# A change to a kernel

A Trainium2 kernel in raw Bass. Each change is traced through the code before it is run; then its result is given, and at the end why.

## The inputs

From the reference program:

~~~python
kernel_name = 'mk_gnn_preln_d1_gnn_r32_ac8a52'
~~~

The reference program's inputs, by name, type and shape:

~~~text
x: float32 [50000, 128]
src: int32 [25000]
dst: int32 [25000]
edge_type_8: int32 [25000]
L0_gnn_W1: float32 [8, 128, 128]
L0_gnn_root1: float32 [128, 128]
L0_gnn_b1: float32 [128]
L0_gnn_W2: float32 [8, 128, 128]
L0_gnn_root2: float32 [128, 128]
L0_gnn_b2: float32 [128]
L0_gnn_W3: float32 [8, 128, 128]
L0_gnn_root3: float32 [128, 128]
L0_gnn_b3: float32 [128]
L0_gnn_g1: float32 [128]
L0_gnn_beta1: float32 [128]
L0_gnn_g2: float32 [128]
L0_gnn_beta2: float32 [128]
L0_gnn_A1: float32 [128, 64]
L0_gnn_a1: float32 [64]
L0_gnn_A2: float32 [64, 1]
L0_gnn_a2: float32 [1]
L0_gnn_C1: float32 [256, 128]
L0_gnn_c1: float32 [128]
L0_gnn_C2: float32 [128, 128]
L0_gnn_c2: float32 [128]
~~~

## The kernel

This version passes the check below. Parts that the changes do not touch are left out, as marked.

~~~python
import concourse.bass as bass
from concourse import mybir
from contextlib import ExitStack
F32 = mybir.dt.float32
I32 = mybir.dt.int32
ALU = mybir.AluOpType
ACT = mybir.ActivationFunctionType
AX = mybir.AxisListType
P = 128
N = 50000
D = 128
E = 25000
R = 8
EPS = 1e-5
SLOPE = 0.1
EP = 125
ET = E // EP
CH = 8
NCH = 26
NT = CH * NCH
RP = NT // 2
SLOTS = NT * P
KEY = 1 << 16
assert EP * ET == E and SLOTS >= E + R * (P - 1) and N < KEY
T = 4
GROUP = P * T
FULL = N // GROUP
TAIL_P, TAIL_T = 112, 3
assert N - FULL * GROUP == TAIL_P * TAIL_T
NG = FULL + 1
GL = FULL // T
assert GL * T == FULL - 1
CONSTS = 21
OFF = 4
def done(n):
    return n + (OFF + 1)
def reuse(n, depth):
    return n + (OFF + 1 - depth)
class Chain:
    def __init__(self, eng, sem):
        self.eng, self.sem, self.n, self.i, self.per = eng, sem, 0, None, 0
    def mark(self, ins):
        ins.then_inc(self.sem, 1)
        self.n += 1
        return self.n
    def wait(self, n=None):
        n = self.n if n is None else n
        self.eng.wait_ge(self.sem, n if self.i is None else self.i * self.per + n)
    def enter(self, i, per, first=0):
        self.i, self.per, self.start = i, per, self.n
        self.first = first
        self.n -= first * per
    def leave(self, times):
        assert self.n + self.first * self.per - self.start == self.per, (self.n, self.start, self.per)
        self.n = self.start + self.per * times
        self.i = None
def gnn_program(nc, t, out):
    ctx = ExitStack()
    with ctx:
        def sb(name, shape, dt=F32):
            return ctx.enter_context(nc.sbuf_tensor(name, shape, dt))
        def pb(name, shape):
            return ctx.enter_context(nc.psum_tensor(name, shape, F32))
        def sem(name):
            return ctx.enter_context(nc.semaphore(name))
        nodes_a = nc.dram_tensor("nodes_a", (N + SLOTS, D), F32).ap()
        nodes_b = nc.dram_tensor("nodes_b", (N + SLOTS, D), F32).ap()
        records = nc.dram_tensor("records", (SLOTS + 2, 2), I32).ap()
        heads = nc.dram_tensor("heads", (RP, 2 * P), F32).ap()
        headkey = nc.dram_tensor("headkey", (RP, 2), F32).ap()
        hidden = nc.dram_tensor("hidden", (NG, P, GROUP), F32).ap()
        table = {1: nodes_a, 2: nodes_b, 3: nodes_a}
        ident = sb("ident", [P, P])
        iota = sb("iota", [P, P])
        ones = sb("ones", [P, P])
        before = sb("before", [P, P])
        W = {l: sb(f"W{l}_sb", [P, R * D]) for l in (1, 2, 3)}
# ... lines 78 to 90 left out
        M = sb("M", [P, NT, D])
        MF = M[:, :, :].rearrange("p j d -> p (j d)")
        G = sb("G", [P, 2 * CH, D])
        S = sb("S", [P, 2, CH, P])
        HT = sb("HT", [P, 2, T * P])
# ... lines 96 to 102 left out
        repA = sb("repA", [P, NT])
        invA = sb("invA", [P, NT])
        woff = sb("woff", [1, NT], I32)
        same = sb("same", [1, NT], I32)
        other = sb("other", [1, NT], I32)
        idx = sb("idx", [P, 2, CH], I32)
        stage = sb("stage", [P, 2, CH, D])
        fixS = sb("fixS", [RP, 2, 2, RP])
        fixto = sb("fixto", [RP, 2], I32)
        fixin = sb("fixin", [RP, 2 * P])
        fixrow = sb("fixrow", [RP, 2, D])
        X = sb("X", [P, T, GROUP])
        O = sb("O", [P, T, GROUP])
        hrow = sb("hrow", [P, 2, GROUP])
        hpre = sb("hpre", [P, 2, GROUP])
        hT = sb("hT", [P, 2, GROUP])
        hsum = sb("hsum", [P, NG])
        xst = sb("xst", [P, 2, T, 6])
        xmv = sb("xmv", [P, 2, T, 2])
        xr = sb("xr", [P, 2, T])
        xsd = sb("xsd", [P, 2, T])
        eps = sb("eps", [P, 1])
        hbar = sb("hbar", [P, 1])
        hbarw = sb("hbarw", [P, P])
        mean = sb("mean", [P, D])
        tmp = sb("tmp", [P, D])
        tmp2 = sb("tmp2", [P, D])
        var = sb("var", [P, D])
        scale = sb("scale", [P, D])
        shift = sb("shift", [P, D])
        scol = sb("scol", [P, 1])
        bcol = sb("bcol", [P, 1])
        gmax = sb("gmax", [P, NG])
        nbias = sb("nbias", [P, NG])
        esum = sb("esum", [P, NG])
        wsum = sb("wsum", [P, NG])
        small = sb("small", [P, 16])
        nrm = sb("nrm", [P, T, T])
        nr2 = sb("nr2", [P, T, T])
        nrm2 = sb("nrm2", [P, T, T])
        def part(p, first, size, dt=F32):
            ap = MF[0:p, first:first + size]
            return ap if dt == F32 else ap.bitcast(dt)
# ... lines 146 to 205 left out
        x_in = [sem(f"x_in{k}") for k in range(T)]
        o_ready = sem("o_ready")
        o_stored = [sem(f"o_stored{k}") for k in range(T)]
        hrow_ready = sem("hrow_ready")
        t_done = sem("t_done")
        pre_ready = sem("pre_ready")
        hT_ready = sem("hT_ready")
        root_done = sem("root_done")
        gath = [sem(f"gath{k}") for k in range(2)]
        g_ready = sem("g_ready")
        ln_ready = sem("ln_ready")
        s_ready = sem("s_ready")
        h_done = sem("h_done")
        h_out = sem("h_out")
# ... lines 220 to 230 left out
        mean_ready = sem("mean_ready")
        cen_ready = sem("cen_ready")
        sq_ready = sem("sq_ready")
        sq_used = sem("sq_used")
# ... lines 235 to 254 left out
        z_ready = sem("z_ready")
        s1_ready = sem("s1_ready")
        sc_done = sem("sc_done")
        q_done = sem("q_done")
        q_out = sem("q_out")
        max_ready = sem("max_ready")
        e_ready = sem("e_ready")
        w_done = sem("w_done")
        q_stored = [sem(f"q_stored{k}") for k in range(2)]
        pool_ready = sem("pool_ready")
        pool_done = sem("pool_done")
        qb_ready = sem("qb_ready")
        q_in = [sem(f"q_in{k}") for k in range(T)]
        f_pre = sem("f_pre")
        f_ready = sem("f_ready")
        f_done = sem("f_done")
        fin_ready = sem("fin_ready")
        nrm_ready = sem("nrm_ready")
        pool_chain = sem("pool_chain")
        act_chain = sem("act_chain")
        dve_chain = sem("dve_chain")
        xv_ready = sem("xv_ready")
        xs_ready = sem("xs_ready")
        lnv_ready = sem("lnv_ready")
        lns_ready = sem("lns_ready")
        var_ready = sem("var_ready")
        sd_ready = sem("sd_ready")
        nsd_ready = sem("nsd_ready")
        passed = sem("passed")
        seen = sem("seen")
        def rows(tab, g, tail=False):
            if tail:
                return tab[FULL * GROUP:N, :].rearrange("(p t) d -> p (t d)", t=TAIL_T)
            return tab[bass.ds(g * GROUP, GROUP), :].rearrange("(p t) d -> p (t d)", t=T)
        def inner(ap, tail):
            return ap[0:TAIL_P, 0:TAIL_T * D] if tail else ap
        def cols(ap, tail):
            ap = ap.rearrange("f (t n) -> f t n", t=T)
            return ap[:, 0:TAIL_T, 0:TAIL_P] if tail else ap
        def four(ap):
            return ap.rearrange("p (t d) -> p t d", t=T)
        def rep4(ap):
            return ap[:, :].unsqueeze(1).to_broadcast([P, T, D])
        PASS = {"root1": 0, "stat1": 1, "root2": 2, "stat2": 3, "root3": 4, "pool": 5, "last": 6}
        USES = [len(range(k, NG, T)) for k in range(T)]
        def x_value(name, g, k):
            return (PASS[name] * USES[k]) * 16 + 16 + g[0] * 16
        READ = {"root1": (hrow_ready, 0), "stat1": (cen_ready, 0), "root2": (t_done, NG), "stat2": (cen_ready, NG),
                "root3": (t_done, 2 * NG), "pool": (t_done, 3 * NG), "last": (o_ready, 3 * NG)}
        ORDER = ["root1", "stat1", "root2", "stat2", "root3", "pool", "last"]
        def scat_base(l, k):
            return 16 * CH * ((13 if k == 0 else 12) + (l - 1) * (NCH // 2))
        def loop_group(i, k):
            return (i, k, i * T + k, False)
        LAST = [(GL, 0, GL * T, False), (GL, 1, FULL, True)]
        def QR(k):
            return G[:, T * k:T * k + T, :].rearrange("p a b -> p (a b)")
        def place(n, k):
            return MF[:, (T * n + k) * GROUP:(T * n + k + 1) * GROUP]
        def embT(k):
            return place(0, k)
        def EX(k):
            return place(1, k)
        def FIN(k):
            return place(2, k)
        def S1(k):
            return place(3, k)[0:D // 2, :]
        def X4(s):
            return place(4, s)
        block = ctx.enter_context(nc.Block())
        def o_value(name, g, k):
            n = {"root1": 0, "root2": 1, "root3": 2, "last": 3}[name]
            return (1 + n * USES[k]) * 16 + g[0] * 16
        ROOT = {"root1": 0, "root2": 1, "root3": 2, "last": 3}
        def pipeline(eng, stages, chain=None, per=0):
            lags = [lag for _, lag in stages]
            def step(n):
                for body, lag in stages:
                    g = n + lag
                    if 0 <= g < NG:
                        body((g // T, g % T, g, g == NG - 1))
            for n in range(-max(lags), T):
                step(n)
            with eng.Fori(1, GL - 1) as i:
                if chain:
                    chain.enter(i, per * T, first=1)
                for k in range(T):
                    for body, lag in stages:
                        di, dk = divmod(k + lag, T)
                        body((i + di, dk, i * T + (k + lag), False))
                if chain:
                    chain.leave(GL - 2)
            for n in range((GL - 1) * T, NG - min(lags)):
                step(n)
        @block.sync
        def _(sp):
# ... lines 351 to 353 left out
            for l in (1, 2, 3):
                consts.append((W[l][:, :].rearrange("i (r o) -> i r o", r=R), t[f"L0_gnn_W{l}"].rearrange("r i o -> i r o")))
                consts.append((root[l][:, :], t[f"L0_gnn_root{l}"]))
                consts.append((brow[l][:, :], t[f"L0_gnn_b{l}"].partition_broadcast(P)))
            for l in (1, 2):
                consts.append((grow[l][:, :], t[f"L0_gnn_g{l}"].partition_broadcast(P)))
                consts.append((betarow[l][:, :], t[f"L0_gnn_beta{l}"].partition_broadcast(P)))
            consts.append((A1[:, :], t["L0_gnn_A1"]))
            consts.append((a1[:, :], t["L0_gnn_a1"].rearrange("(p o) -> p o", o=1)))
            consts.append((A2[:, :], t["L0_gnn_A2"]))
            consts.append((a2[:, :], t["L0_gnn_a2"].partition_broadcast(P)))
            consts.append((C1[:, :, :], t["L0_gnn_C1"].rearrange("(h i) o -> i h o", h=2)))
            consts.append((c1[:, :], t["L0_gnn_c1"].rearrange("(p o) -> p o", o=1)))
            consts.append((C2[:, :], t["L0_gnn_C2"]))
            consts.append((c2row[:, :], t["L0_gnn_c2"].partition_broadcast(P)))
            assert len(consts) == CONSTS
            for a, b in consts:
# ... lines 371 to 373 left out
            sp.dma_start(records[SLOTS:SLOTS + 2, :].rearrange("(o s) two -> o (s two)", o=1), pad_i[0:1, 0:4]).then_inc(pads_in, 16)
            sp.wait_ge(spare0, 1)
            zr = SLOTS // T
            for k in range(T):
                for tab in ((nodes_a,), (nodes_b,))[k % 2]:
                    lo = N + (k // 2) * (SLOTS // 2)
                    sp.dma_start(tab[lo:lo + SLOTS // 2, :].rearrange("(p a t) d -> p a (t d)", p=P, t=T),
                                 O[:, k:k + 1, :].to_broadcast([P, SLOTS // 2 // P // T, GROUP])).then_inc(o_stored[k], 16)
            def load(name, tab, g):
                k = g[1]
                read, base = READ[name]
                sp.wait_ge(read, reuse(g[2] + base, T))
                sp.dma_start(inner(X[:, k, :], g[3]), rows(tab, g[2], g[3])).then_inc(x_in[k], 16)
            def store(name, tab, g):
                k = g[1]
                sp.wait_ge(o_ready, done(ROOT[name] * NG + g[2]))
                sp.dma_start(rows(tab, g[2], g[3]), inner(O[:, k, :], g[3])).then_inc(o_stored[k], 16)
            def start_pass(name):
                if name != "root1":
                    read, base = READ[ORDER[ORDER.index(name) - 1]]
                    sp.wait_ge(read, done(base + NG - 1))
            def node_pass(name, tab_in, tab_out, extra=None):
                start_pass(name)
                stages = [(lambda g: load(name, tab_in, g), 3)]
                if extra:
                    stages.append((extra, 3))
                if tab_out is not None:
                    stages.append((lambda g: store(name, tab_out, g), 0))
                pipeline(nc.sync, stages)
            node_pass("root1", t["x"], nodes_a)
            sp.wait_ge(scat[0], scat_base(1, 0))
            sp.wait_ge(scat[1], scat_base(1, 1))
            for k in range(3):
                sp.dma_start(rec3[k], records[k:k + SLOTS, :].rearrange("(q s) two -> q s two", s=L2)).then_inc(rec_in, 16)
            sp.wait_ge(hk_ready, 1)
            sp.dma_start(headkey, fk2[:, 0:2]).then_inc(hk_stored, 16)
            sp.wait_ge(hk_stored, 16)
            sp.dma_start(fkall, headkey.rearrange("q h -> (q h)").partition_broadcast(P)).then_inc(hk_in, 16)
            for l in (1, 2, 3):
                if l > 1:
                    node_pass(f"root{l}", table[l - 1], table[l])
                sp.wait_ge(m_out, done(2 * NCH * l - 1))
                sp.dma_start(heads.rearrange("(o q) s -> o q s", o=1), MF[0:1, :].rearrange("o (q s) -> o q s", s=2 * P)).then_inc(heads_out, 16)
                sp.wait_ge(heads_out, 16 * l)
                sp.dma_start(fixin[:, :], heads).then_inc(heads_in, 16)
                for k in range(2):
                    sp.wait_ge(scat[k], scat_base(l + 1, k))
                sp.wait_ge(fixed, 32 * l)
                if l < 3:
                    node_pass(f"stat{l}", table[l], None)
            def store_q(g):
                sp.wait_ge(q_out, done(g[2]))
                sp.dma_start(hidden[bass.ds(g[2], 1), :, :].rearrange("g f n -> (g f) n"), hpre[:, g[1] % 2, :]).then_inc(q_stored[g[1] % 2], 16)
            start_pass("pool")
            pipeline(nc.sync, [(lambda g: load("pool", nodes_a, g), 3), (store_q, 0)])
            sp.wait_ge(q_stored[0], 16 * (NG // 2))
            sp.wait_ge(q_stored[1], 16 * (NG // 2))
            def load_q(g):
                sp.wait_ge(f_pre, reuse(g[2], T))
                sp.dma_start(QR(g[1]), hidden[bass.ds(g[2], 1), :, :].rearrange("g f n -> (g f) n")).then_inc(q_in[g[1]], 16)
            sp.wait_ge(qb_ready, 1)
            node_pass("last", t["x"], out, extra=load_q)
            for k in range(T):
                sp.wait_ge(o_stored[k], (1 + 4 * USES[k]) * 16)
        @block.gpsimd
        def _(pool):
# ... lines 440 to 455 left out
            def sort_chunk(c, n, s):
                if c is not s:
                    pool.wait_ge(scat[s], n * (16 * CH))
                    pool.sem_inc(seen)
                ch.mark(nc.gpsimd.tensor_copy(idx[0:EP, s, :], posI[:, bass.ds(c * CH, CH)]))
                ch.mark(nc.gpsimd.tensor_copy(recst[:, s, :, :], recE[:, bass.ds(c * CH, CH), :]))
                ch.wait()
                pool.sem_inc(seen)
                for k in range(CH):
                    pool.indirect_dma_start(out=records[:, :], out_offset=bass.IndirectOffsetOnAxis(ap=idx[0:EP, s, k:k + 1], axis=0),
                                            in_=recst[:, s, k, :], in_offset=None).then_inc(scat[s], 16)
            NE = ET // CH
# ... lines 468 to 476 left out
            def gather_chunk(l, c, n, s, tab):
                pool.wait_ge(h_done, reuse(2 * NCH * (l - 1) + c * 2 + 1, 4))
                pool.sem_inc(seen)
                ch.mark(nc.gpsimd.tensor_copy(idx[:, s, :], srcA[:, bass.ds(c * CH, CH)]))
                ch.wait()
                pool.sem_inc(seen)
                for k in range(CH):
                    pool.indirect_dma_start(out=G[:, s * CH + k, :], out_offset=None, in_=tab[:, :],
                                            in_offset=bass.IndirectOffsetOnAxis(ap=idx[:, s, k:k + 1], axis=0)).then_inc(gath[s], 16)
            def scatter_chunk(l, c, n, s, tab):
                for k in range(CH):
                    pool.wait_ge(staged, done(NT * (l - 1) + c * CH + k))
                    pool.sem_inc(seen)
                    if k == 0:
                        ch.mark(nc.gpsimd.tensor_copy(idx[:, s, :], toA[:, bass.ds(c * CH, CH)]))
                        ch.wait()
                        pool.sem_inc(seen)
                    pool.indirect_dma_start(out=tab[:, :], out_offset=bass.IndirectOffsetOnAxis(ap=idx[:, s, k:k + 1], axis=0),
                                            in_=stage[:, s, k, :], in_offset=None, compute_op=ALU.add).then_inc(scat[s], 16)
# ... lines 496 to 500 left out
                    ch.leave(NCH // 2)
                for k in range(T):
                    pool.wait_ge(o_stored[k], (1 + l * USES[k]) * 16)
                for k in range(2):
                    pool.wait_ge(gath[k], 16 * CH * (NCH // 2) * l)
                with nc.gpsimd.Fori(0, NCH // 2) as i:
                    ch.enter(i, 2)
                    for s in range(2):
                        scatter_chunk(l, i * 2 + s, i, s, table[l])
                    ch.leave(NCH // 2)
                for k in range(2):
                    pool.wait_ge(scat[k], scat_base(l + 1, k))
                pool.wait_ge(fix_ready, l)
                for h in range(2):
                    pool.indirect_dma_start(out=table[l][:, :], out_offset=bass.IndirectOffsetOnAxis(ap=fixto[:, h:h + 1], axis=0),
                                            in_=fixrow[:, h, :], in_offset=None, compute_op=ALU.add).then_inc(fixed, 16)
                pool.wait_ge(fixed, 32 * l)
        @block.scalar
        def _(act):
            ch = Chain(act, act_chain)
            for s_ in (pre_ready, h_out, m_out, staged, sq_ready, q_out, f_pre, z_ready, e_ready, ss_ready,
                       xs_ready, lns_ready, nsd_ready):
                act.sem_inc(s_, OFF)
            act.wait_ge(consts_in, 16 * CONSTS)
            def evac_t(name, g):
                n = ROOT[name] * NG + g[2]
                s = g[1] % 2
                act.wait_ge(t_done, done(n))
                if name == "root1":
                    act.wait_ge(root_done, reuse(n, 2))
                    nc.scalar.activation(cols(hT[:, s, :], g[3]), cols(psT[s][:, :], g[3]), ACT.Relu,
                                         accum_out=hsum[:, bass.ds(g[2], 1)]).then_inc(hT_ready, 1)
                else:
                    act.wait_ge(hT_ready, reuse(n, 2))
                    nc.scalar.activation(cols(hpre[:, s, :], g[3]), cols(psT[s][:, :], g[3]), ACT.Identity,
                                         scale=scol[:, 0:1], bias=bcol[:, 0:1]).then_inc(pre_ready, 1)
            def evac_h(l, c, b):
                n = 2 * NCH * (l - 1) + c * 2 + b
                act.wait_ge(h_done, done(n))
                act.wait_ge(m_done, reuse(n, 2))
                nc.scalar.activation(HT[:, b, :], psH[b][:, :], ACT.Copy).then_inc(h_out, 1)
            def evac_m(l, c, b):
                n = 2 * NCH * (l - 1) + c * 2 + b
                act.wait_ge(m_done, done(n))
                nc.scalar.activation(MF[:, bass.ds(c * (CH * D) + b * (T * D), T * D)], psM[b][:, :], ACT.Copy).then_inc(m_out, 1)
            def relu_g(l, c, s):
                act.wait_ge(lnv_ready, done(c))
                nc.scalar.activation(lnsd[:, s, :], lnmv[:, s, :, 1], ACT.Sqrt, bias=eps[:, 0:1]).then_inc(lns_ready, 1)
                act.wait_ge(ln_ready, done(c))
                for k in range(CH):
                    last = nc.scalar.activation(G[:, s * CH + k, :], G[:, s * CH + k, :], ACT.Relu,
                                                scale=lnr[:, s, k:k + 1], bias=lnb[:, s, k:k + 1])
                last.then_inc(g_ready, 1)
            def std_x(g):
                act.wait_ge(xv_ready, done(g[2]))
                nc.scalar.activation(xsd[:, g[1] % 2, :], xmv[:, g[1] % 2, :, 1], ACT.Sqrt, bias=eps[:, 0:1]).then_inc(xs_ready, 1)
            act.wait_ge(made, 7)
            pipeline(nc.scalar, [(std_x, 2), (lambda g: evac_t("root1", g), 0)])
            for n, (h, dst_ap) in enumerate([(h, a) for a in (srcA, toA, repA, invA) for h in range(2)]):
                act.wait_ge(slot_done, n + 1)
                nc.scalar.activation(dst_ap[:, h:NT:2], psT[n % 2][:, 0:RP], ACT.Copy).then_inc(slot_out, 1)
            for l in (1, 2, 3):
                if l == 1:
                    with nc.scalar.Fori(0, NCH // 2) as i:
                        for s in range(2):
                            c = i * 2 + s
                            relu_g(1, c, s)
                            for b in range(2):
                                evac_h(1, c, b)
                            for b in range(2):
                                evac_m(1, c, b)
                else:
                    act.wait_ge(bn_ready, l - 1)
                    def chunk(c, groups):
                        for n, step in enumerate(("t", "t", "h0", "t", "m0", "t", "h1", "m1")):
                            if step == "t":
                                if groups:
                                    evac_t(f"root{l}", groups.pop(0))
                            elif step[0] == "h":
                                evac_h(l, c, int(step[1]))
                            else:
                                evac_m(l, c, int(step[1]))
# ... lines 583 to 602 left out
                if l < 3:
                    def square(g):
                        n = (l - 1) * NG + g[2]
                        act.wait_ge(cen_ready, done(n))
                        act.wait_ge(sq_used, reuse(n, 2))
                        nc.scalar.activation(hpre[:, g[1] % 2, :], hrow[:, g[1] % 2, :], ACT.Square).then_inc(sq_ready, 1)
                    pipeline(nc.scalar, [(square, 0)])
                    act.wait_ge(var_ready, l)
                    nc.scalar.activation(tmp2[:, :], var[:, :], ACT.Sqrt).then_inc(sd_ready, 1)
            act.wait_ge(root_done, done(3 * NG - 1))
            act.wait_ge(hT_ready, done(3 * NG - 1))
            def pool_t(g):
                act.wait_ge(t_done, done(g[2] + 3 * NG))
                act.wait_ge(q_done, reuse(g[2], 4))
                act.wait_ge(w_done, reuse(g[2], 4))
                nc.scalar.activation(embT(g[1]), psT[g[1] % 2][:, :], ACT.Copy).then_inc(hT_ready, 1)
            def pool_z(g):
                act.wait_ge(a_done, done(g[2]))
                act.wait_ge(s1_ready, reuse(g[2], 2))
                nc.scalar.activation(hrow[0:D // 2, g[1] % 2, :], psO[g[1] % 2][0:D // 2, :], ACT.Identity, bias=a1[:, 0:1]).then_inc(z_ready, 1)
            def pool_q(g):
                s = g[1] % 2
                act.wait_ge(q_done, done(g[2]))
                if not (isinstance(g[2], int) and g[2] < 2):
                    act.wait_ge(q_stored[s], g[0] * 32 + (0 if g[1] < 2 else 16))
                nc.scalar.activation(hpre[:, s, :], psM[s][:, :], ACT.Copy).then_inc(q_out, 1)
            def pool_e(g):
                act.wait_ge(max_ready, done(g[2]))
                act.wait_ge(w_done, reuse(g[2], 4))
                nc.scalar.activation(cols(EX(g[1]), g[3]), cols(psH[g[1] % 2][:, :], g[3]), ACT.Exp, bias=nbias[:, bass.ds(g[2], 1)],
                                     accum_out=esum[:, bass.ds(g[2], 1)]).then_inc(e_ready, 1)
            pipeline(nc.scalar, [(pool_t, 1), (pool_z, 0), (pool_q, 0), (pool_e, -2)])
            act.wait_ge(pool_ready, 1)
            nc.scalar.activation(hsum[:, :], gmax[:, :], ACT.Exp, bias=small[:, 0:1]).then_inc(pool_done, 1)
            act.wait_ge(qb_ready, 1)
            def last_q(g):
                act.wait_ge(q_in[g[1]], g[0] * 16 + 16)
                act.wait_ge(f_ready, reuse(g[2], 2))
                nc.scalar.activation(hpre[:, g[1] % 2, :], QR(g[1]), ACT.Identity, bias=small[:, 4:5]).then_inc(f_pre, 1)
            def last_s(g):
                act.wait_ge(fin_ready, done(g[2]))
                act.wait_ge(o_ready, reuse(g[2] + 3 * NG, 4))
                for k in range(T):
                    last = nc.scalar.activation(X4(g[1] % 2)[:, k * D:(k + 1) * D], FIN(g[1])[:, k * D:(k + 1) * D], ACT.Square,
                                                accum_out=nrm[:, g[1], k:k + 1])
                last.then_inc(ss_ready, 1)
            def last_r(g):
                act.wait_ge(nrm_ready, done(g[2]))
                act.wait_ge(o_ready, reuse(g[2] + 3 * NG, 4))
                nc.scalar.activation(nr2[:, g[1], :], nrm[:, g[1], :], ACT.Sqrt).then_inc(nsd_ready, 1)
            pipeline(nc.scalar, [(last_q, 2), (last_s, 0), (last_r, -1)])
        @block.tensor
        def _(pe):
            for s_ in (t_done, root_done, h_done, m_done, a_done, sc_done, q_done, f_done, sq_used):
                pe.sem_inc(s_, OFF)
            pe.wait_ge(made, 7)
# ... lines 659 to 662 left out
            def node_t(name, g):
                s = g[1] % 2
                if name == "root1":
                    n = g[2]
                    pe.wait_ge(hrow_ready, done(g[2]))
                    rows_ = hrow[:, s, :]
                else:
# ... lines 670 to 672 left out
                if name in ("root1", "pool"):
                    pe.wait_ge(hT_ready, reuse(n, 2))
                else:
                    pe.wait_ge(pre_ready, reuse(n - NG, 2))
                for k in range(T):
                    last = nc.tensor.transpose(psT[s][:, k * P:(k + 1) * P], four(rows_)[:, k, :], ident[:, :])
                last.then_inc(t_done, 1)
            def node_r(l, g):
                s = g[1] % 2
                n = (l - 1) * NG + g[2]
                pe.wait_ge(hT_ready, done(n))
                pe.wait_ge(o_ready, reuse(n, 2))
                for k in range(T):
                    last = nc.tensor.matmul(psO[s][:, k * D:(k + 1) * D], lhsT=hT[:, s, k * P:(k + 1) * P], rhs=root[l][:, :],
                                            start=True, stop=True)
                last.then_inc(root_done, 1)
            def edge_s(l, c, s, b):
                n = 2 * NCH * (l - 1) + c * 2 + b
                if b == 0:
                    pe.wait_ge(g_ready, done(NCH * (l - 1) + c))
                    pe.wait_ge(s_ready, done(NCH * (l - 1) + c))
                pe.wait_ge(h_out, reuse(n, 2))
                for k in range(T):
                    last = nc.tensor.matmul(psH[b][:, k * P:(k + 1) * P], lhsT=G[:, s * CH + b * T + k, :], rhs=S[:, s, b * T + k, :],
                                            start=True, stop=True)
                last.then_inc(h_done, 1)
            def edge_w(l, c, b, offs_):
                n = 2 * NCH * (l - 1) + c * 2 + b
                pe.wait_ge(h_out, done(n))
                pe.wait_ge(m_out, reuse(n, 2))
                for k in range(T):
                    last = nc.tensor.matmul(psM[b][:, k * D:(k + 1) * D], lhsT=HT[:, b, k * P:(k + 1) * P],
                                            rhs=W[l][:, bass.ds(offs_[b * T + k], D)], start=True, stop=True)
                last.then_inc(m_done, 1)
            def offsets(c):
                return [nc.tensor.value_load(woff[0:1, bass.ds(c * CH + k, 1)], min_val=0, max_val=(R - 1) * D) for k in range(CH)]
            pipeline(nc.tensor, [(lambda g: node_t("root1", g), 1), (lambda g: node_r(1, g), 0)])
# ... lines 710 to 726 left out
            for l in (1, 2, 3):
# ... lines 728 to 738 left out
                    def chunk(c, s, groups):
                        o_ = offsets(c)
                        todo = [("t", 0), ("t", 1), ("s", 0), ("r", 0), ("t", 2), ("w", 0), ("r", 1), ("t", 3), ("s", 1), ("r", 2), ("w", 1), ("r", 3)]
                        for what, k in todo:
                            if what == "s":
                                edge_s(l, c, s, k)
                            elif what == "w":
                                edge_w(l, c, k, o_)
                            elif k < len(groups):
                                node_t(f"root{l}", groups[k]) if what == "t" else node_r(l, groups[k])
# ... lines 749 to 755 left out
                if l == 1:
                    pe.wait_ge(hT_ready, done(NG - 1))
                else:
                    pe.wait_ge(pre_ready, done((l - 1) * NG - 1))
# ... lines 760 to 764 left out
                if l < 3:
# ... lines 766 to 772 left out
                    def squares(g):
                        n = (l - 1) * NG + g[2]
                        pe.wait_ge(sq_ready, done(n))
                        kp, w = (TAIL_P, TAIL_T * D) if g[3] else (P, GROUP)
                        nc.tensor.matmul(psM[0][:, 0:w], lhsT=ones[0:kp, :], rhs=hpre[0:kp, g[1] % 2, 0:w], start=isinstance(g[2], int) and g[2] == 0,
                                         stop=g[3]).then_inc(sq_used, 1)
                    pipeline(nc.tensor, [(squares, 0)])
                    pe.wait_ge(bn_rows, l)
                    nc.tensor.transpose(psM[1][:, 0:P], scale[:, :], ident[:, :])
                    nc.tensor.transpose(psM[1][:, P:2 * P], shift[:, :], ident[:, :]).then_inc(col_done, 1)
            def pool_a(g):
                pe.wait_ge(hT_ready, done(g[2] + 3 * NG))
                pe.wait_ge(z_ready, reuse(g[2], 2))
                nc.tensor.matmul(psO[g[1] % 2][0:D // 2, :], lhsT=A1[:, :], rhs=embT(g[1]), start=True, stop=True).then_inc(a_done, 1)
            def pool_c(g):
                pe.wait_ge(q_out, reuse(g[2], 2))
                nc.tensor.matmul(psM[g[1] % 2][:, :], lhsT=C1[:, 0, :], rhs=embT(g[1]), start=True, stop=True).then_inc(q_done, 1)
            def pool_s(g):
                pe.wait_ge(s1_ready, done(g[2]))
                pe.wait_ge(e_ready, reuse(g[2], 2))
                nc.tensor.matmul(psH[g[1] % 2][:, :], lhsT=A2rep[:, :], rhs=S1(g[1]), start=True, stop=True).then_inc(sc_done, 1)
            pe.wait_ge(o_ready, done(3 * NG - 1))
            pipeline(nc.tensor, [(lambda g: node_t("pool", g), 1), (pool_a, 0), (pool_c, 0), (pool_s, -1)])
            pe.wait_ge(pool_ready, 2)
            nc.tensor.matmul(psM[0][:, 0:1], lhsT=C1[:, 1, :], rhs=small[:, 3:4], start=True, stop=True).then_inc(pool_done, 1)
            def last_c(g):
                pe.wait_ge(f_ready, done(g[2]))
                pe.wait_ge(fin_ready, reuse(g[2], 2))
                for k in range(T):
                    last = nc.tensor.matmul(psO[g[1] % 2][:, k * D:(k + 1) * D], lhsT=hT[:, g[1] % 2, k * P:(k + 1) * P], rhs=C2[:, :],
                                            start=True, stop=True)
                last.then_inc(f_done, 1)
            pipeline(nc.tensor, [(last_c, 0)])
        @block.vector
        def _(dve):
            ch = Chain(dve, dve_chain)
            V = nc.vector
            for s_ in (o_ready, hrow_ready, hT_ready, g_ready, ln_ready, s_ready, cen_ready, s1_ready, max_ready, w_done, f_ready, fin_ready, nrm_ready,
                       xv_ready, lnv_ready):
                dve.sem_inc(s_, OFF)
            V.memset(z0, 0.0)
            V.memset(hsum[:, :], 0.0)
            V.memset(O[:, :, :], 0.0).then_inc(spare0, 1)
            ch.mark(V.memset(pad_i, 0))
            ch.wait()
            V.memset(pad_i.rearrange("p (s two) -> p s two", two=2)[:, :, 0], R * KEY).then_inc(pads_made, 1)
            dve.wait_ge(made, 7)
            dve.wait_ge(edges_in, 48)
            V.tensor_copy(dst_f, dst_i)
            ch.mark(V.tensor_copy(typ_f, typ_i))
            ch.wait()
            for r in range(R):
                V.tensor_scalar(hot[:, r, :], typ_f, float(r), None, ALU.is_equal)
            ch.mark(V.memset(small[:, 13:14], 0.0))
            ch.wait()
            for r in range(R):
                V.tensor_tensor_scan(run[:, r, :], hot[:, r, :], z0, 0.0, ALU.add, ALU.add)
            ch.mark(V.scalar_tensor_tensor(term, typ_f, float(KEY), dst_f, ALU.mult, ALU.add))
            ch.wait()
# ... lines 832 to 838 left out
            ch.wait()
            ch.mark(V.tensor_copy(tot, toti))
            ch.mark(V.memset(tbase[:, 0:1], 0.0))
            ch.wait()
            for r in range(1, R):
                ch.mark(V.tensor_tensor(tbase[:, r:r + 1], tbase[:, r - 1:r], tot[:, r - 1:r], ALU.add))
                ch.wait()
            ch.mark(V.tensor_tensor(offs, tbase[0:EP, :], psM[0][0:EP, 0:R], ALU.add))
            ch.wait()
            ch.mark(V.scalar_tensor_tensor(pos_f, run[:, 0, :], offs[:, 0:1], hot[:, 0, :], ALU.add, ALU.mult))
            for r in range(1, R):
                ch.mark(V.scalar_tensor_tensor(term, run[:, r, :], offs[:, r:r + 1], hot[:, r, :], ALU.add, ALU.mult))
                ch.wait()
                ch.mark(V.tensor_tensor(pos_f, pos_f, term, ALU.add))
                ch.wait()
            V.tensor_copy(posI, pos_f).then_inc(pos_ready, 1)
            dve.wait_ge(consts_in, 16 * CONSTS)
            ch.mark(V.tensor_copy(A2rep[:, :], A2[:, 0:1].to_broadcast([D // 2, P])))
            def stat_x(g):
                s = g[1] % 2
                dve.wait_ge(x_in[g[1]], x_value("root1", g, g[1]))
                dve.wait_ge(hrow_ready, reuse(g[2], 2))
                for k in range(T):
                    last = V.bn_stats(xst[:, s, k, :], four(X[:, g[1], :])[:, k, :])
                ch.mark(last)
                ch.wait()
                dve.sem_inc(passed)
                for k in range(T):
                    last = V.bn_aggr(xmv[:, s, k, :], xst[:, s, k, :])
                last.then_inc(xv_ready, 1)
            def norm_x(g):
                s = g[1] % 2
                dve.wait_ge(xs_ready, done(g[2]))
                ch.mark(V.reciprocal(xr[:, s, :], xsd[:, s, :]))
                ch.wait()
                dve.wait_ge(t_done, reuse(g[2], 2))
                for k in range(T):
                    last = V.tensor_scalar(four(hrow[:, s, :])[:, k, :], four(X[:, g[1], :])[:, k, :], xmv[:, s, k, 0:1], xr[:, s, k:k + 1],
                                           ALU.subtract, ALU.mult)
                last.then_inc(hrow_ready, 1)
            def lrelu(l, g):
                n = (l - 1) * NG + g[2]
                s = g[1] % 2
                dve.wait_ge(pre_ready, done(n - NG))
                dve.wait_ge(root_done, reuse(n, 2))
                a = cols(hpre[:, s, :], g[3])
                V.scalar_tensor_tensor(cols(hT[:, s, :], g[3]), a, SLOPE, a, ALU.mult, ALU.max,
                                       accum_out=hsum[:, bass.ds(g[2], 1)]).then_inc(hT_ready, 1)
            def bias(l, g):
                n = (l - 1) * NG + g[2]
                dve.wait_ge(root_done, done(n))
                dve.wait_ge(o_stored[g[1]], o_value(f"root{l}", g, g[1]))
                V.tensor_tensor(four(O[:, g[1], :]), four(psO[g[1] % 2][:, :]), rep4(brow[l]), ALU.add).then_inc(o_ready, 1)
            pipeline(V, [(stat_x, 2), (norm_x, 1), (lambda g: bias(1, g), 0)], ch, 2)
            dve.wait_ge(rec_in, 48)
            key, prv, nxt = v["keyR"], v["prevR"], v["nextR"]
            V.tensor_copy(prv, rec3[0][:, :, 0])
            V.tensor_copy(key, rec3[1][:, :, 0])
            V.tensor_copy(nxt, rec3[2][:, :, 0])
            V.tensor_copy(keyi, rec3[1][:, :, 0])
            ch.mark(V.tensor_copy(v["srcR"], rec3[1][:, :, 1]))
            ch.wait()
            slot = v["slotR"]
            V.tensor_tensor(v["firstR"], key, prv, ALU.not_equal)
            V.tensor_tensor(v["w0"], key, nxt, ALU.not_equal)
            V.tensor_scalar(v["realR"], key, float(R * KEY), None, ALU.is_lt)
            ch.mark(V.tensor_scalar(lowi, keyi, KEY - 1, None, ALU.bitwise_and))
            ch.wait()
            V.tensor_copy(v["dstR"], lowi)
            ch.mark(V.tensor_tensor(v["w1"], v["firstR"], slot, ALU.mult))
            ch.wait()
            ch.mark(V.tensor_tensor_scan(v["rs"], v["w1"], v["w1"], 0.0, ALU.max, ALU.max))
            ch.mark(V.tensor_scalar(v["nf"], slot, -float(SLOTS), None, ALU.add))
            ch.wait()
            ch.mark(V.tensor_tensor(v["re"], v["nf"], v["w0"], ALU.mult))
# ... lines 914 to 944 left out
            ch.wait()
            ch.mark(V.scalar_tensor_tensor(v["w1"], re, float(SLOTS + 1), v["rs"], ALU.add, ALU.subtract))
            V.tensor_scalar(v["tsR"][:, 0:P], slot[:, 0:1].to_broadcast([RP, P]), 0.0, None, ALU.add)
            ch.mark(V.tensor_scalar(v["tsR"][:, P:L2], slot[:, P:P + 1].to_broadcast([RP, P]), 0.0, None, ALU.add))
# ... lines 949 to 951 left out
            ch.wait()
            ch.mark(V.scalar_tensor_tensor(v["w1"], v["w0"], 1.0, v["tsR"], ALU.add, ALU.subtract))
            ch.wait()
            ch.mark(V.tensor_tensor(v["w1"], v["w1"], v["realR"], ALU.mult))
# ... lines 956 to 960 left out
            ch.wait()
            ch.mark(V.tensor_tensor(v["toR"], v["dstR"], v["w1"], ALU.subtract))
            ch.wait()
            ch.mark(V.tensor_tensor(v["toR"], v["toR"], v["w0"], ALU.mult))
            ch.wait()
            ch.mark(V.tensor_tensor(v["toR"], v["toR"], v["w1"], ALU.add))
            ch.wait()
            h0 = lambda ap: ap.rearrange("q (h s) -> q h s", h=2)[:, :, 0]
            ch.mark(V.tensor_tensor(fv, h0(v["rs"]), h0(v["tsR"]), ALU.is_lt))
            ch.wait()
# ... lines 971 to 977 left out
            ch.wait()
            ch.mark(V.tensor_tensor(fk, fk, jR, ALU.subtract))
            ch.wait()
            V.tensor_scalar(fk2[:, 0:2], fk, -1.0, None, ALU.add).then_inc(hk_ready, 1)
# ... lines 982 to 1026 left out
            def build_s(l, c, s):
                dve.wait_ge(h_done, reuse(2 * NCH * (l - 1) + c * 2 + 1, 4))
                for k in range(CH):
                    j = c * CH + k
                    last = V.tensor_scalar(S[:, s, k, :], iota[:, :], repA[:, bass.ds(j, 1)], invA[:, bass.ds(j, 1)], ALU.is_equal, ALU.mult)
                last.then_inc(s_ready, 1)
            def norm_g1(c, n, s):
                dve.wait_ge(gath[s], n * (16 * CH) + 16 * CH)
# ... lines 1035 to 1037 left out
                ch.wait()
                dve.wait_ge(g_ready, reuse(c, 2))
                dve.sem_inc(passed)
                for k in range(CH):
                    last = V.bn_aggr(lnmv[:, s, k, :], lnst[:, k, :])
                last.then_inc(lnv_ready, 1)
                dve.wait_ge(lns_ready, done(c))
                ch.mark(V.reciprocal(lnr[:, s, :], lnsd[:, s, :]))
                ch.wait()
                V.scalar_tensor_tensor(lnb[:, s, :], lnmv[:, s, :, 0], -1.0, lnr[:, s, :], ALU.mult, ALU.mult).then_inc(ln_ready, 1)
            def norm_g(l, c, n, s):
                dve.wait_ge(gath[s], (NCH // 2) * (16 * CH) * (l - 1) + n * (16 * CH) + 16 * CH)
                g8 = G[:, s * CH:(s + 1) * CH, :]
                rep8 = lambda ap: ap[:, :].unsqueeze(1).to_broadcast([P, CH, D])
                ch.mark(V.tensor_tensor(g8, g8, rep8(scale), ALU.mult))
                ch.wait()
                ch.mark(V.tensor_tensor(g8, g8, rep8(shift), ALU.add))
                ch.wait()
                V.scalar_tensor_tensor(g8, g8, SLOPE, g8, ALU.mult, ALU.max).then_inc(g_ready, 1)
            for l in (1, 2, 3):
                if l == 1:
# ... lines 1059 to 1065 left out
                    def chunk(c, n, s, groups):
                        build_s(l, c, s)
                        norm_g(l, c, n, s)
                        for k in range(len(groups) + 1):
                            if k < len(groups):
                                lrelu(l, groups[k])
                            if k > 0:
                                bias(l, groups[k - 1])
# ... lines 1074 to 1081 left out
                if l == 3:
                    break
                dve.wait_ge(hT_ready, done(NG * l - 1))
                ch.mark(V.tensor_reduce(hbar[:, :], hsum[:, :], AX.X, ALU.add))
                ch.wait()
# ... lines 1087 to 1094 left out
                def centre(g):
                    n = (l - 1) * NG + g[2]
                    dve.wait_ge(x_in[g[1]], x_value(f"stat{l}", g, g[1]))
                    dve.wait_ge(sq_ready, reuse(n, 2))
                    V.tensor_tensor(four(hrow[:, g[1] % 2, :]), four(X[:, g[1], :]), rep4(mean), ALU.subtract).then_inc(cen_ready, 1)
                pipeline(V, [(centre, 0)])
                dve.wait_ge(sq_used, done(NG * l - 1))
# ... lines 1102 to 1110 left out
                ch.wait()
                V.tensor_tensor(shift[:, :], betarow[l][:, :], tmp[:, :], ALU.subtract).then_inc(bn_rows, 1)
                dve.wait_ge(col_done, l)
                V.tensor_copy(scol[:, :], psM[1][:, 0:1])
                V.tensor_copy(bcol[:, :], psM[1][:, P:P + 1]).then_inc(bn_ready, 1)
                dve.wait_ge(bn_ready, l)
            def pool_s1(g):
                dve.wait_ge(z_ready, done(g[2]))
                z = hrow[0:D // 2, g[1] % 2, :]
                dve.wait_ge(sc_done, reuse(g[2], 4))
                V.scalar_tensor_tensor(S1(g[1]), z, SLOPE, z, ALU.mult, ALU.max).then_inc(s1_ready, 1)
            def pool_max(g):
                dve.wait_ge(sc_done, done(g[2]))
                c = bass.ds(g[2], 1)
                ch.mark(V.tensor_reduce(gmax[:, c], cols(psH[g[1] % 2][:, :], g[3]), AX.XY, ALU.max))
                ch.wait()
                V.tensor_scalar(nbias[:, c], gmax[:, c], -1.0, None, ALU.mult).then_inc(max_ready, 1)
            def pool_w(g):
                dve.wait_ge(e_ready, done(g[2]))
                V.scalar_tensor_tensor(cols(X4(g[1] % 2), g[3]), cols(EX(g[1]), g[3]), 1.0, cols(embT(g[1]), g[3]), ALU.mult, ALU.mult,
                                       accum_out=wsum[:, bass.ds(g[2], 1)]).then_inc(w_done, 1)
            pipeline(V, [(pool_s1, 0), (pool_max, -1), (pool_w, -2)], ch, 1)
            ch.mark(V.tensor_scalar(gmax[:, :], gmax[:, :], a2[:, 0:1], None, ALU.add))
# ... lines 1134 to 1149 left out
            def last_f(g):
                dve.wait_ge(f_pre, done(g[2]))
                dve.wait_ge(f_done, reuse(g[2], 2))
                a = hpre[:, g[1] % 2, :]
                V.scalar_tensor_tensor(hT[:, g[1] % 2, :], a, SLOPE, a, ALU.mult, ALU.max).then_inc(f_ready, 1)
            def last_b(g):
                dve.wait_ge(f_done, done(g[2]))
                V.tensor_tensor(four(FIN(g[1])), four(psO[g[1] % 2][:, :]), rep4(c2row), ALU.add).then_inc(fin_ready, 1)
            def last_m(g):
                dve.wait_ge(ss_ready, done(g[2]))
                V.tensor_scalar(nrm[:, g[1], :], nrm[:, g[1], :], 1e-24, None, ALU.max).then_inc(nrm_ready, 1)
            def last_o(g):
                k4 = g[1]
                dve.wait_ge(nsd_ready, done(g[2]))
                ch.mark(V.reciprocal(nrm2[:, k4, :], nr2[:, k4, :]))
                ch.wait()
                dve.wait_ge(x_in[k4], x_value("last", g, k4))
                dve.wait_ge(o_stored[k4], o_value("last", g, k4))
                for k in range(T):
                    last = V.scalar_tensor_tensor(four(O[:, k4, :])[:, k, :], four(FIN(k4))[:, k, :], nrm2[:, k4, k:k + 1],
                                                  four(X[:, k4, :])[:, k, :], ALU.mult, ALU.add)
                last.then_inc(o_ready, 1)
            pipeline(V, [(last_f, 1), (last_b, 0), (last_m, -1), (last_o, -2)], ch, 1)
INPUTS = ["x", "src", "dst", "edge_type_8"] + ["L0_gnn_" + n for n in
          ("W1", "root1", "b1", "W2", "root2", "b2", "W3", "root3", "b3", "g1", "beta1", "g2", "beta2",
           "A1", "a1", "A2", "a2", "C1", "c1", "C2", "c2")]
def kernel(**inputs):
# ... lines 1177 to 1181 left out
    for name in INPUTS:
        a = np.ascontiguousarray(inputs[name])
        arrays["in_" + name] = a
        t[name] = nc.dram_tensor("in_" + name, a.shape, mybir.dt.from_np(a.dtype), kind="ExternalInput").ap()
    out = nc.dram_tensor("result", (N, D), F32, kind="ExternalOutput").ap()
# ... lines 1187 to 1190 left out
~~~

## The check

Each version is built for the chip and then run in the instruction-level simulator with its race detector on. The run must end, and the outputs must be finite and agree with the reference within bounds. A version can fail by a data race, a semaphore race, a deadlock, NaN or inf, wrong values, a read of memory that it has not written, or a refusal by the build. The simulator fills memory that was never written with NaN and refuses most reads of bytes that still belong to an earlier tile.

## Change 1, to the kernel above

~~~diff
--- before.py
+++ after.py
@@ -121,6 +121,7 @@
         xmv = sb("xmv", [P, 2, T, 2])
         xr = sb("xr", [P, 2, T])
         xsd = sb("xsd", [P, 2, T])
+        xb = sb("xb", [P, 2, T])
         eps = sb("eps", [P, 1])
         hbar = sb("hbar", [P, 1])
         hbarw = sb("hbarw", [P, P])
@@ -275,6 +276,7 @@
         dve_chain = sem("dve_chain")
         xv_ready = sem("xv_ready")
         xs_ready = sem("xs_ready")
+        xf_ready = sem("xf_ready")
         lnv_ready = sem("lnv_ready")
         lns_ready = sem("lns_ready")
         var_ready = sem("var_ready")
@@ -392,15 +394,15 @@
                 if name != "root1":
                     read, base = READ[ORDER[ORDER.index(name) - 1]]
                     sp.wait_ge(read, done(base + NG - 1))
-            def node_pass(name, tab_in, tab_out, extra=None):
+            def node_pass(name, tab_in, tab_out, extra=None, behind=0):
                 start_pass(name)
                 stages = [(lambda g: load(name, tab_in, g), 3)]
                 if extra:
                     stages.append((extra, 3))
                 if tab_out is not None:
-                    stages.append((lambda g: store(name, tab_out, g), 0))
+                    stages.append((lambda g: store(name, tab_out, g), -behind))
                 pipeline(nc.sync, stages)
-            node_pass("root1", t["x"], nodes_a)
+            node_pass("root1", t["x"], nodes_a, behind=3)
             sp.wait_ge(scat[0], scat_base(1, 0))
             sp.wait_ge(scat[1], scat_base(1, 1))
             for k in range(3):
@@ -519,7 +521,7 @@
         def _(act):
             ch = Chain(act, act_chain)
             for s_ in (pre_ready, h_out, m_out, staged, sq_ready, q_out, f_pre, z_ready, e_ready, ss_ready,
-                       xs_ready, lns_ready, nsd_ready):
+                       xs_ready, lns_ready, nsd_ready, hrow_ready):
                 act.sem_inc(s_, OFF)
             act.wait_ge(consts_in, 16 * CONSTS)
             def evac_t(name, g):
@@ -555,7 +557,15 @@
                 act.wait_ge(xv_ready, done(g[2]))
                 nc.scalar.activation(xsd[:, g[1] % 2, :], xmv[:, g[1] % 2, :, 1], ACT.Sqrt, bias=eps[:, 0:1]).then_inc(xs_ready, 1)
             act.wait_ge(made, 7)
-            pipeline(nc.scalar, [(std_x, 2), (lambda g: evac_t("root1", g), 0)])
+            def norm_x(g):
+                s = g[1] % 2
+                act.wait_ge(xf_ready, done(g[2]))
+                act.wait_ge(t_done, reuse(g[2], 2))
+                for k in range(T):
+                    last = nc.scalar.activation(four(hrow[:, s, :])[:, k, :], four(X[:, g[1], :])[:, k, :], ACT.Identity,
+                                                scale=xr[:, s, k:k + 1], bias=xb[:, s, k:k + 1])
+                last.then_inc(hrow_ready, 1)
+            pipeline(nc.scalar, [(norm_x, 1), (lambda g: evac_t("root1", g), 0), (std_x, 3)])
             for n, (h, dst_ap) in enumerate([(h, a) for a in (srcA, toA, repA, invA) for h in range(2)]):
                 act.wait_ge(slot_done, n + 1)
                 nc.scalar.activation(dst_ap[:, h:NT:2], psT[n % 2][:, 0:RP], ACT.Copy).then_inc(slot_out, 1)
@@ -807,7 +817,7 @@
         def _(dve):
             ch = Chain(dve, dve_chain)
             V = nc.vector
-            for s_ in (o_ready, hrow_ready, hT_ready, g_ready, ln_ready, s_ready, cen_ready, s1_ready, max_ready, w_done, f_ready, fin_ready, nrm_ready,
+            for s_ in (o_ready, xf_ready, hT_ready, g_ready, ln_ready, s_ready, cen_ready, s1_ready, max_ready, w_done, f_ready, fin_ready, nrm_ready,
                        xv_ready, lnv_ready):
                 dve.sem_inc(s_, OFF)
             V.memset(z0, 0.0)
@@ -857,7 +867,6 @@
             def stat_x(g):
                 s = g[1] % 2
                 dve.wait_ge(x_in[g[1]], x_value("root1", g, g[1]))
-                dve.wait_ge(hrow_ready, reuse(g[2], 2))
                 for k in range(T):
                     last = V.bn_stats(xst[:, s, k, :], four(X[:, g[1], :])[:, k, :])
                 ch.mark(last)
@@ -866,16 +875,13 @@
                 for k in range(T):
                     last = V.bn_aggr(xmv[:, s, k, :], xst[:, s, k, :])
                 last.then_inc(xv_ready, 1)
-            def norm_x(g):
+            def factors_x(g):
                 s = g[1] % 2
                 dve.wait_ge(xs_ready, done(g[2]))
+                dve.wait_ge(hrow_ready, reuse(g[2], 2))
                 ch.mark(V.reciprocal(xr[:, s, :], xsd[:, s, :]))
                 ch.wait()
-                dve.wait_ge(t_done, reuse(g[2], 2))
-                for k in range(T):
-                    last = V.tensor_scalar(four(hrow[:, s, :])[:, k, :], four(X[:, g[1], :])[:, k, :], xmv[:, s, k, 0:1], xr[:, s, k:k + 1],
-                                           ALU.subtract, ALU.mult)
-                last.then_inc(hrow_ready, 1)
+                V.scalar_tensor_tensor(xb[:, s, :], xmv[:, s, :, 0], -1.0, xr[:, s, :], ALU.mult, ALU.mult).then_inc(xf_ready, 1)
             def lrelu(l, g):
                 n = (l - 1) * NG + g[2]
                 s = g[1] % 2
@@ -889,7 +895,7 @@
                 dve.wait_ge(root_done, done(n))
                 dve.wait_ge(o_stored[g[1]], o_value(f"root{l}", g, g[1]))
                 V.tensor_tensor(four(O[:, g[1], :]), four(psO[g[1] % 2][:, :]), rep4(brow[l]), ALU.add).then_inc(o_ready, 1)
-            pipeline(V, [(stat_x, 2), (norm_x, 1), (lambda g: bias(1, g), 0)], ch, 2)
+            pipeline(V, [(stat_x, 3), (factors_x, 2), (lambda g: bias(1, g), -1)], ch, 2)
             dve.wait_ge(rec_in, 48)
             key, prv, nxt = v["keyR"], v["prevR"], v["nextR"]
             V.tensor_copy(prv, rec3[0][:, :, 0])
~~~

### Trace

1. Diff in order.
 - New SBUF tile `xb` [P,2,T], 32 bytes per partition; new semaphore `xf_ready`.
 - `node_pass` gains `behind`; the root1 `store` lag goes from 0 to -3.
 - The OFF bump of `hrow_ready` moves to ACT, and DVE bumps `xf_ready` instead.
 - ACT gets `norm_x` (reads X, `xr`, `xb`; writes `hrow`). Its stages are norm_x 1, evac_t 0, std_x 3.
 - `stat_x` loses its wait on `hrow_ready`.
 - DVE `norm_x` becomes `factors_x` (writes `xr`, `xb`) and loses its `t_done` wait.
 - DVE lags go from 2, 1, 0 to 3, 2, -1.

2. Sizes. 50000/512 gives FULL=97, so NG=98 and GL=24. The Fori runs i=1..22, so n=4..91. The largest lagged group is 91+3=94, and the smallest is 4-3=1. For store, `divmod(0-3,4)` is (-1,1), so g[0]=i-1 and the slot is 1: correct. Tails run to 98-min(lags): SP n=92..100 (store 97 at n=100), DVE n=92..98 (bias 97 at 98), ACT n=92..97. Every group is covered.

3. Chain on DVE. `per`=2: one mark in `stat_x`, one in `factors_x`. Four trips give 8 marks, and `leave` asserts 8. At i=1 the wait is 8+(n0-8+local)=n0+local, which is right whatever the prologue count n0.

4. `hrow_ready` values. ACT alone bumps by 4 and then increments once per group. SP load g waits g+1. Loads 0..3 need at most 4, met by OFF; load 4 needs 5, which is norm_x(0). One engine does all increments, so no value can be met by a different increment. The ACT bump precedes its `consts_in` wait, so nothing there delays it. `xf_ready` is bumped and incremented by DVE alone. `start_pass("stat1")` still waits 102 = done(97).

5. Do the moved stages form a cycle? At step n:
 - DVE stat_x(n+3) needs load(n+3), issued at SP step n, which needs norm_x(n-1) from ACT step n-2.
 - DVE factors_x(n+2) needs xs(n+2) and hrow(n), both from ACT step n-1.
 - ACT step n-1 runs norm_x(n), needing xf(n) from DVE step n-2 and t_done(n-2) from PE step n-3. Then evac_t(n-1) needs t_done(n-1) from PE step n-2 and root_done(n-3). Then std_x(n+2) needs xv(n+2) from DVE step n-1.
 - DVE bias(n-1) needs root_done(n-1) from PE step n-1, which needs hrow(n) and hT(n-1) from ACT step n-1.
 - PE node_r(n) needs bias(n-2), from DVE step n-1.
 - SP store(n-3) needs bias(n-3), from DVE step n-2. bias(n-1) needs store(n-5), from SP step n-2.
 Each edge goes to an earlier step or an earlier producer in the ordering SP, DVE, ACT, PE within a step; bias(n-1) depends on step n-1 only. There is no cycle.

6. First trips. DVE -3: stat0. ACT -3: std0. DVE -2: stat1, factors0 (hrow≥3). ACT -2: std1. DVE -1: stat2, factors1 (hrow≥4). ACT -1: norm0, std2. DVE 0: stat3, factors2 (hrow≥5, norm0 done). ACT 0: norm1, evac0, std3. DVE 1: stat4 (load 4 needs hrow≥5), factors3 (hrow≥6), bias0. It moves. At the end factors97 runs at DVE step 95, needing xs97 from ACT step 94 and hrow(95), also ACT step 94.

7. Does removing `stat_x`'s wait expose `xst`? bn_stats(g) overwrites the slot read by bn_aggr(g-2). factors_x(g-2) runs one step before stat_x(g) and waited xs(g-2); std_x(g-2) waited xv(g-2), incremented by the last bn_aggr(g-2). That chain closes it. For g=2: stat2 at step -1, factors0 at step -2.

8. Does it expose `xmv`? bn_aggr(g) overwrites what std_x(g-2) read (covered by the same xs wait) and what the `xb` instruction of factors_x(g-2) read on DVE. That instruction has no chain mark. Between it and bn_aggr(g) stand the four bn_stats and `ch.wait()` on the last of them. The Vector queue is strict FIFO according to the Trainium skill, and the reader is an earlier instruction in that queue, behind which a later marked one has already completed. The overwrite cannot precede its read.

9. `xsd`: std_x(g) overwrites what reciprocal(g-2) read. std_x(g) waits xv(g), from stat_x(g) after factors_x(g-2), whose `ch.wait()` waited for that reciprocal. Ordered.

10. `xr` and `xb`: factors_x(g) waits hrow done(g-2), so ACT norm_x(g-2) has finished reading. `xr` to `xb` on the same engine, the read-after-write that the Trainium skill calls unsafe without a semaphore, has `ch.wait()`. norm_x waits `xf_ready`, incremented by the `xb` write; `xr` was already waited for. The `xb` name is written before its first read, all T columns of slot s.

11. X. ACT now reads X without waiting `x_in`. DVE waited it in stat_x(g), then xv, xs and xf carry the order. Reload of the slot waits hrow(g-4), after both DVE and ACT reads. For tail g=97, slot 1, the unwritten corner keeps group 93's finite data.

12. `hrow`: ACT norm_x(g) waits t_done done(g-2), so the transposes of that slot are finished. In stat1, DVE `centre` writes `hrow` after `x_in`, whose load follows `start_pass` on hrow_ready=102; the PE reads have ended through root_done(97), waited by bias(97). Part of `node_t` is left out, but its root1 branch is printed.

13. O. The root1 value is 16+g[0]*16: zero-fill plus g[0] stores. bias(g) therefore waits store(g-4), and store(g) follows bias(g), so no two DMAs mix on one `o_stored[k]`. Pool's layer-1 scatters wait `(1+USES[k])*16`, all stores. The record loads follow the last store without depending on anything later.

14. Operands. ACT Identity with [P,1] fp32 scale and bias has the shape `relu_g` uses. x*r - mean*r equals (x-mean)*r up to rounding. The strided `xmv[:, s, :, 0]` mirrors the `lnb` instruction in `norm_g1`. A table set lacking Identity is not a risk: the Trainium skill puts it among the cheap fillers of every set. SBUF growth is 32 bytes; the total cannot be formed from the printed lines.

15. Weighing. No fault was found. The riskiest new access is bn_aggr(g) overwriting `xmv` after the removed `hrow_ready` wait; factors_x(g-2)'s wait on `xs_ready` and the `ch.wait()` inside stat_x close it. The forecast is a pass, with the remaining doubt on same-engine order in the detector and on the unseen lines.

Verdict before the run: it passes the check (chance of passing: 88 in 100).

### Result

The version passed the check.

## Why change 1 passed

A near version deadlocked:

~~~text
DeadlockException: Deadlock detected!
simulate(): machine quiescent with 10 timeline(s) still parked — deadlock:
  Core 0: DVE waits for SP, SP waits for DVE.
  The program has branches, so an instruction said to be still to come may never run.
  Core 0: DVE is stuck at I-8198 (BNStats, kernel.py:871): x_in0 (Sem106) is 16 and must be >= 32. SP I-95 (DMACopy, kernel.py:388) would add 16, but comes 1 instruction after I-93, where SP is stuck; 26 more instructions would add to it.
[cut]
~~~

From that version to this one:

~~~diff
--- before.py
+++ after.py
@@ -395,5 +395,5 @@
                     read, base = READ[ORDER[ORDER.index(name) - 1]]
                     sp.wait_ge(read, done(base + NG - 1))
-            def node_pass(name, tab_in, tab_out, extra=None):
+            def node_pass(name, tab_in, tab_out, extra=None, behind=0):
                 start_pass(name)
                 stages = [(lambda g: load(name, tab_in, g), 3)]
@@ -401,7 +401,7 @@
                     stages.append((extra, 3))
                 if tab_out is not None:
-                    stages.append((lambda g: store(name, tab_out, g), 0))
+                    stages.append((lambda g: store(name, tab_out, g), -behind))
                 pipeline(nc.sync, stages)
-            node_pass("root1", t["x"], nodes_a)
+            node_pass("root1", t["x"], nodes_a, behind=3)
             sp.wait_ge(scat[0], scat_base(1, 0))
             sp.wait_ge(scat[1], scat_base(1, 1))
~~~

The change could most easily have broken on SP's in-order stream. DVE's stages are now `(stat_x, 3), (factors_x, 2), (lambda g: bias(1, g), -1)`, so bias(n) is issued at DVE step n+1, after stat_x(n+4).

The near version kept the store at lag 0. SP step 0 issued load(3), then store(0), which waits `o_ready` done(0) = 5, that is bias(0). DVE reaches bias(0) at step 1, after stat_x(4). That stage waits for `x_in0` to reach 32, and load(4) comes only at SP step 1, behind store(0). The message shows this pair: DVE stuck at BNStats with `x_in0` at 16 and 32 needed, and DMACopy I-95 one instruction after I-93. It does not describe I-93; likely it is store(0) or its wait.

`node_pass("root1", t["x"], nodes_a, behind=3)` keeps it right. SP step n issues load(n+3), then store(n-3), which needs bias(n-3) from DVE step n-2. The stat_x of that step is group n+1, already loaded. By the same count a lag of -1 would be enough (not run).

The rule comes from the code: a wait on an in-order stream must not stand before the load that its producer's stream needs first. The message confirms it.

The trace in hindsight. The forecast was right. Step 5 decided it: "SP store(n-3) needs bias(n-3), from DVE step n-2" sits safely behind the loads. It did not work out that lag 0 would close a cycle, and step 15 named the `xmv` overwrite as the riskiest place instead.

One statement is false, in step 5: "bias(n-1) depends on step n-1 only". It also waits `o_stored` for store(n-5), which SP issues at step n-2, as the same step says earlier. The absence of a cycle stands.

Step 12 rested in part on `node_t`, partly left out, though its root1 branch is printed. The pass settles the doubts about the detector's view of same-engine order and about the unseen SBUF total. It settles nothing about the chip.

To carry over. When a software-pipelined engine issues a result later than the next load it must consume, recount the lag of every in-order stream that waits for that result, and check that the needed load is issued before that wait.
